# A change to a kernel

A Trainium2 kernel in raw Bass. Each change is traced through the code before it is run; then its result is given, and at the end why.

## The inputs

From the reference program:

~~~python
kernel_name = 'mk_seq_preln_d1_jaxref_r2_9c740d'
~~~

The reference program's inputs, by name, type and shape:

~~~text
L0_attn_x: float32 [8, 1024, 512]
L0_attn_W_DQ: float32 [512, 128]
L0_attn_W_UQ: float32 [128, 512]
L0_attn_W_QR: float32 [128, 256]
L0_attn_W_DKV: float32 [512, 128]
L0_attn_W_UK: float32 [128, 512]
L0_attn_W_UV: float32 [128, 512]
L0_attn_W_KR: float32 [512, 16]
L0_attn_W_O: float32 [512, 512]
L0_ffn_w_gate: float32 [1408, 512]
L0_ffn_w_up: float32 [1408, 512]
L0_ffn_w_down: float32 [512, 1408]
~~~

## The kernel

This version passes the check below. Parts that the changes do not touch are left out, as marked.

~~~python
from contextlib import ExitStack
import numpy as np
import concourse.bass as bass
from concourse import mybir
F32 = mybir.dt.float32
F32R = mybir.dt.float32r
I32 = mybir.dt.int32
U8 = mybir.dt.uint8
ALU = mybir.AluOpType
ACT = mybir.ActivationFunctionType
AX_X = mybir.AxisListType.X
P = 128
BANK = 512
S = 1024
D = 512
HEADS, DH, DR = 16, 32, 16
LAT = 128
DC = D // P
NI = 4
# ... lines 20 to 25 left out
SCALE = 1.0 / float(np.sqrt(np.float32(DH + DR)))
P_MAX = float(np.exp(CLIP * SCALE))
P_MIN = float(np.exp(-CLIP * SCALE))
def rope_tables():
# ... lines 30 to 32 left out
    reps = P // (DR // 2)
    turn = np.tile(np.concatenate([-sin, sin]), (P // DR, 1))
    planes = [np.tile(-sin, (reps, 1)), np.tile(cos, (reps, 1)), np.tile(sin, (reps, 1)), turn]
    return np.ascontiguousarray(np.stack(planes).astype(np.float32))
def own(eng, sem, count):
    eng.wait_ge(sem, count)
# ... lines 39 to 43 left out
SCALES_STEPS, ROUND_STEPS = 4, 3
# ... lines 45 to 48 left out
def fp4_scales(dve, x, amax, scale, inv, sem, base):
    dve.tensor_reduce(amax, blocks_of(x), AX_X, ALU.max, apply_absolute_value=True).then_inc(sem, 1)
    own(dve, sem, base + 1)
    dve.tensor_scalar(scale, amax, SIXTH * MAGIC, MIN_SCALE * MAGIC, ALU.mult, ALU.max).then_inc(sem, 1)
    own(dve, sem, base + 2)
    dve.reciprocal(inv, scale).then_inc(sem, 1)
    own(dve, sem, base + 3)
    dve.tensor_scalar(inv, inv, TIES, None, ALU.mult).then_inc(sem, 1)
CODE_ZERO = 64.0
CODE_STEP = float(2 ** 23)
CODES = 4
CONSTANT_BYTES = float(np.frombuffer(bytes([64] * CODES), np.float32)[0])
def fp4_half_scales(dve, x, amax, scale, inv, sem, base):
    dve.tensor_reduce(amax, blocks_of(x), AX_X, ALU.max, apply_absolute_value=True).then_inc(sem, 1)
    own(dve, sem, base + 1)
    dve.tensor_scalar(scale, amax, SIXTH / 2, MIN_SCALE / 2, ALU.mult, ALU.max).then_inc(sem, 1)
    own(dve, sem, base + 2)
    dve.reciprocal(inv, scale).then_inc(sem, 1)
    own(dve, sem, base + 3)
    dve.tensor_scalar(inv, inv, TIES / CODE_STEP, None, ALU.mult).then_inc(sem, 1)
def fp4_round(dve, y, big, tmp, sem, base):
    bits = big.bitcast(I32)
    dve.tensor_scalar(bits, bits, EXPONENT, TOP_MANTISSA, ALU.bitwise_and, ALU.bitwise_or).then_inc(sem, 1)
    own(dve, sem, base + 1)
    dve.scalar_tensor_tensor(out=tmp, in0=big, scalar=1.5, in1=y, op0=ALU.max, op1=ALU.add).then_inc(sem, 1)
    own(dve, sem, base + 2)
    dve.scalar_tensor_tensor(out=y, in0=big, scalar=1.5, in1=tmp, op0=ALU.max, op1=ALU.subtract,
# ... lines 76 to 83 left out
class Front:
    def __init__(self, nc, ctx, t):
        def sb(name, shape, dt=F32):
            return ctx.enter_context(nc.sbuf_tensor("sb_" + name, shape, dt, side="right"))
        def sem(name):
            return ctx.enter_context(nc.semaphore(name))
        self.kq_raw = sb("kq_raw", [P, 2, S])
        self.qr = sb("qr0", [P, S], F32R)
        self.kr_hi, self.kr_lo = (sb(f"kr_{x}0", [P, S], F32R) for x in ("hi", "lo"))
        self.v = sb("v0", [P, S // P, P])
# ... lines 94 to 98 left out
        self.piece_amax, self.piece_scale, self.piece_inv = (sb(f"piece_{x}", [P, WP // QB])
                                                             for x in ("amax", "scale", "inv"))
        self.bound = sb("bound", [P, P])
        self.ones = sb("ones", [P, DH])
        self.s_cst = sem("cst")
        self.raw_loaded = sem("raw_loaded")
        self.loaded = [sem(f"group_loaded{s}") for s in range(2)]
# ... lines 106 to 112 stand in the diff
        for s in range(2):
            for c in range(2):
                sp.dma_start(self.rq_v[s, c, b, :, :, cols], self.r_out[:, half, s, c]).then_inc(self.stored[half], 16)
# ... lines 116 to 121 left out
    def load_raw(self, sp, g):
        for k in range(2):
# ... lines 124 to 133 stand in the diff
    def load_values(self, sp, g, done, v):
        sp.dma_start(v[:], self.t["v"][g].rearrange("(k p) d -> p k d", p=P)).then_inc(done, 16)
def projections(nc, t, B, front):
    with ExitStack() as ctx:
        def sb(name, shape, dt=F32):
            return ctx.enter_context(nc.sbuf_tensor("sb_" + name, shape, dt))
        def sem(name):
            return ctx.enter_context(nc.semaphore(name))
# ... lines 142 to 148 left out
        kr_raw = sb("kr_raw", [P, DC, DR])
# ... lines 150 to 154 left out
        moments = sb("moments", [P, 4, 2])
        vareps = sb("vareps", [P, 4])
        negmean = sb("negmean", [P, 4])
        rstd = sb("rstd", [P, 4])
        shift = sb("shift", [P, 4])
# ... lines 160 to 164 left out
        rope = sb("rope", [P, 4, S])
        turned_kr = sb("turned_kr", [DR, 2, BANK])
# ... lines 167 to 183 left out
        s_rstd = sem("rstd_done")
# ... lines 185 to 202 left out
        kq_v = t["kq"].rearrange("k (b m i) p t -> k b (i p) m t", m=GROUPS, i=NI)
# ... lines 204 to 231 left out
        def _(sp):
# ... lines 233 to 266 left out
            def body(n, b, half, last):
# ... lines 268 to 273 left out
                for s in range(2):
                    for copy in range(2):
                        sp.dma_start(t["kr"][s, b * 2 + copy, :, cols],
                                     kr_out[0:DR, half, s, :]).then_inc(stored[half], 16)
# ... lines 278 to 296 left out
        def _(pool):
            pool.memset(mhalf[:], -0.5).then_inc(s_rstd, 1)
            pool.sem_inc(rope_lo, 2)
            pool.wait_ge(s_rstd, 1)
            def inverse_deviation(m):
# ... lines 302 to 304 left out
                pool.tensor_tensor(rstd[:], vareps[:], mhalf[:], ALU.pow).then_inc(s_rstd, 1)
                own(pool, s_rstd, m * 2 + 2)
                pool.tensor_tensor(shift[:], negmean[:], rstd[:], ALU.mult).then_inc(s_rstd, 1)
# ... lines 308 to 314 left out
            def body(n, b, half, last):
                for k, name in enumerate(("KR", "R")):
# ... lines 317 to 325 left out
                    pool.tensor_tensor(lo, a, hi, ALU.subtract).then_inc(rope_lo, 1)
# ... lines 327 to 330 left out
        def _(act):
            def normalise(m, u):
                act.wait_ge(s_rstd, m * 2 + 3)
                for s in range(2):
                    j = 2 * u + s
                    i = act.activation(xhat[:, u, s, :], xin[:, u, s, :], ACT.Identity, bias=shift[:, j:j + 1],
                                       scale=rstd[:, j:j + 1])
                i.then_inc(xin_free, 1)
# ... lines 339 to 342 left out
            def round_x(u, number, ring_slot):
                act.wait_ge(ps_ready, number + 1)
                src = ring[ring_slot][:].rearrange("p s (c q) -> p s c q", c=DC)
                dst = xt_hi[:, :, u * 256:(u + 1) * 256].rearrange("p c (s q) -> p s c q", s=2)
                for s in range(2):
                    i = act.copy(dst[:, s], src[:, s])
                i.then_inc(act_hi, 1)
# ... lines 350 to 356 left out
            def body(n, b, half, last):
                units = units_of(last)
                act.wait_ge(stored[half], b * STORES1 + STORES1)
                for name in units:
# ... lines 361 to 379 left out
                    if name == ("R" if last else "K1"):
                        act.wait_ge(rope_sum, n * 2 + 1)
                        act.copy(kr_out[0:DR, half, 0, :].bitcast(F32R), turned_kr[:, 0, :]).then_inc(rope_hi, 1)
# ... lines 383 to 387 left out
        def _(dve):
# ... lines 389 to 392 left out
            def row_stats(m):
# ... lines 394 to 399 left out
                for j in range(4):
                    dve.bn_aggr(moments[:, j, :], stats[:, j, :]).then_inc(s_stat, 1)
                own(dve, s_stat, m * 10 + 8)
                if not (isinstance(m, int) and m == 0):
                    dve.wait_ge(s_rstd, m * 2 + 1)
                dve.tensor_scalar(negmean[:], moments[:, :, 0], -1.0, None, ALU.mult).then_inc(s_stat, 1)
                dve.tensor_scalar(vareps[:], moments[:, :, 1], LN_EPS, None, ALU.add).then_inc(s_stat, 1)
            def rest_of_x(u, where, hi_count, free_count):
                dve.wait_ge(act_hi, hi_count)
                src = ring[where][:].rearrange("p s (c q) -> p s c q", c=DC)
                dst = xt_lo[:, :, u * 256:(u + 1) * 256].rearrange("p c (s q) -> p s c q", s=2)
                hi = xt_hi[:, :, u * 256:(u + 1) * 256].rearrange("p c (s q) -> p s c q", s=2)
                for s in range(2):
                    i = dve.tensor_tensor(dst[:, s], src[:, s], hi[:, s].bitcast(F32), ALU.subtract)
                i.then_inc(dve_free, 1)
                if u == 1:
                    own(dve, dve_free, free_count)
                    dve.sem_inc(xt_done, 1)
            row_stats(0)
            dve.wait_ge(s_whi, 1)
            dve.tensor_tensor(w_lo[:, 0:O_KR], w_raw[:, 0:O_KR], w_hi[:, 0:O_KR].bitcast(F32),
                              ALU.subtract).then_inc(s_wlo, 1)
# ... lines 422 to 425 left out
            for parity in range(2):
                dve.tensor_copy(krw[:, :, 8 * parity:8 * parity + 8], kr_raw[:, :, parity:DR:2]).then_inc(s_kr, 1)
                dve.tensor_copy(krw[:, :, 40 - 8 * parity:48 - 8 * parity], kr_raw[:, :, parity:DR:2]).then_inc(s_kr, 1)
# ... lines 429 to 433 left out
            dve.tensor_tensor(w_lo[:, O_KR:NW], w_raw[:, O_KR:NW], w_hi[:, O_KR:NW].bitcast(F32),
                              ALU.subtract).then_inc(s_wlo, 1)
# ... lines 436 to 438 left out
            def quantise_first(n):
# ... lines 440 to 444 left out
                dve.tensor_tensor(y, blocks_of(piece_in[:]), spread(piece_inv[:], WP // QB),
                                  ALU.mult).then_inc(piece_ready, 1)
            def quantise_rest(n):
                own(dve, piece_ready, n + 1)
                dve.tensor_scalar(piece_big[:], piece_y[:], MAGIC, None, ALU.mult).then_inc(piece_magic, 1)
# ... lines 450 to 452 left out
                dve.tensor_tensor(y, y, spread(piece_scale[:], WP // QB), ALU.mult).then_inc(piece_done, 1)
            def body(n, b, half, last):
                units = units_of(last)
                his = [u for u in HI1 if u in units]
                for name in units:
# ... lines 458 to 461 left out
                    if name[0] == "C":
                        k = int(name[1])
                        dve.wait_ge(act_hi, hi_count)
                        dve.tensor_tensor(c_lo[:, k], ps[:, 0], c_hi[:, k].bitcast(F32),
                                          ALU.subtract).then_inc(dve_free, 1)
                    elif name == "KR":
# ... lines 468 to 471 left out
                        dve.tensor_tensor(turned_kr[:, 1, :], ps[32:32 + DR, 0, :], rope[32:32 + DR, 3, pos],
                                          ALU.mult).then_inc(dve_free, 1)
                    elif name == "R":
# ... lines 475 to 479 left out
                        dve.tensor_tensor(turned[:, 1], ps[:, 1, :].unsqueeze(1).to_broadcast([P, 2, BANK]),
                                          rope[:, 0:2, pos], ALU.mult).then_inc(dve_free, 1)
                        if not last:
                            quantise_rest(n)
                    elif name[0] == "X":
                        rest_of_x(int(name[1]), slot(units, name), hi_count,
# ... lines 486 to 553 left out
            blocks(pe, body)
RING2 = 3
PROBS = 6
# ... lines 557 to 563 stand in the diff
TOTAL = "total"
DENOMS = [0, 1, 2, 3, 8, 9, 10, 11, TOTAL]
DENOMS_AT = {3: [0], 4: [1], 5: [2], 6: [3], 9: [8], 11: [9]}
# ... lines 567 to 576 left out
CHUNK = 2 * NI * S // P
class Ahead:
    def __init__(self, nc, ctx, t):
        def sb(name, shape, dt=F32):
            return ctx.enter_context(nc.sbuf_tensor("sb_" + name, shape, dt))
        def sem(name):
            return ctx.enter_context(nc.semaphore(name))
        self.ident = sb("ident3", [P, P])
        self.x1 = sb("x1", [P, 4, D])
# ... lines 586 to 611 left out
        self.inv_v = t["dinv"].rearrange("a p c -> (a p c)").rearrange("(b g i j q) -> b j i g q", g=GROUPS, i=NI, q=P,
# ... lines 613 to 621 left out
    def load_x(self, sp, b, j):
        i = j % 2
        b, j = (b + 1, j - TILES) if j >= TILES else (b, j)
        sp.dma_start(self.x1[:, j % 4, :], self.x_v[b, j]).then_inc(self.x_loaded[i], 16)
    def load_inverse(self, sp, b, j):
        b, j = (b + 1, j - TILES) if j >= TILES else (b, j)
        for i in range(NI):
            sp.dma_start(self.inv_in[i * DH:(i + 1) * DH],
                         self.inv_v[b, j, i].unsqueeze(0).to_broadcast([DH, GROUPS, P])).then_inc(self.inv_loaded, 16)
    def divide_tile(self, pool, i, inverses, loads):
# ... lines 632 to 634 left out
        pool.tensor_tensor(at, at, self.inv_in[:], ALU.mult).then_inc(self.at_divided, 1)
# ... lines 636 to 644 left out
def attention(nc, t, B, front, ahead):
    with ExitStack() as ctx:
        def sb(name, shape, dt=F32):
            return ctx.enter_context(nc.sbuf_tensor("sb_" + name, shape, dt))
        def sem(name):
            return ctx.enter_context(nc.semaphore(name))
# ... lines 651 to 653 left out
        split0 = [sb(f"{x}0", [P, S], F32R) for x in ("k_hi", "k_lo", "q_hi", "q_lo")]
        split1 = [sb(f"{x}1", [P, S], F32R) for x in ("k_hi", "k_lo", "q_hi", "q_lo")]
        low_probs = sb("probs", [P, PROBS - 2, NI, BANK])
# ... lines 657 to 659 left out
        qr = [front.qr, sb("qr1", [P, S], F32R)]
        kr_hi = [front.kr_hi, sb("kr_hi1", [P, S], F32R)]
        kr_lo = [front.kr_lo, sb("kr_lo1", [P, S], F32R)]
        v_sb = [front.v, sb("v1", [P, S // P, P])]
# ... lines 664 to 679 left out
        loaded = front.loaded
# ... lines 681 to 692 left out
        dn_v = t["dn"].rearrange("a p c -> (a p c)").rearrange("(g i q) -> g i q", i=NI, q=S)
# ... lines 694 to 706 left out
        def following(it2, s):
# ... lines 708 to 722 left out
        def _(sp):
            def load_raw(it2, s):
                g = it2 * 2 + s
                sp.wait_ge(raw_split, g * 2 + 2)
# ... lines 727 to 736 stand in the diff
                sp.wait_ge(w_done, it2 + 1)
                sp.dma_start(t["wq_all"][2 * B + it2], w_sb[:]).then_inc(w_stored, 16)
            def store(it2, s, half):
# ... lines 740 to 743 left out
                sp.dma_start(dn_v[it2 * 2 + s, :, half * BANK:(half + 1) * BANK],
                             d_sb[0:P:DH, :]).then_inc(d_stored[half], 16)
# ... lines 746 to 753 left out
            def body(it2, s, first, last):
                if not first:
                    store(*preceding(it2, s), 1)
                    if not last:
                        sp.wait_ge(pv_done, step_no(it2, s, 0) + PROBS)
                        load(*following(it2, s))
# ... lines 760 to 766 left out
                if last:
                    sp.dma_start(ahead.ident[:], t["ident"]).then_inc(ahead.s_id, 16)
                    sp.dma_start(ahead.x1[:], t["W_O"].rearrange("(c p) n -> p c n", p=P)).then_inc(ahead.s_wo, 16)
# ... lines 770 to 796 left out
        def _(pool):
            ahead.divide_tile(pool, 0, 16 * NI, 16)
        @block.scalar
        def _(act):
# ... lines 801 to 811 left out
            def exponentials(it2, s, k, first, between=None):
# ... lines 813 to 826 left out
                for pair in range(2):
                    act.wait_ge(sc_ready, number * 2 + (pair + 1))
                    act.activation(probs(k)[:, 2 * pair:2 * pair + 2, off:BANK],
                                   scores[(2 * k + pair) % RING2][:, :, off:BANK], ACT.Exp,
                                   scale=SCALE).then_inc(sc_free, 1)
# ... lines 832 to 844 left out
            def body(it2, s, first, last):
                for k in range(NS):
# ... lines 847 to 864 left out
                    if last and 7 <= k < 7 + GROUPS:
                        if k == 7:
                            act.wait_ge(ahead.s_wo, 16)
                        act.copy(ahead.wo_hi[:, k - 7], ahead.x1[:, k - 7]).then_inc(ahead.s_wo_hi, 1)
# ... lines 869 to 873 left out
        def _(dve):
# ... lines 875 to 903 left out
            def rest_of_raw(it2, s, k):
                dve.wait_ge(raw_rounded, it2 * 4 + (s * 2 + k + 1))
                dve.tensor_tensor((k_lo, q_lo)[k][s][:], kq_raw[:, k], (k_hi, q_hi)[k][s][:].bitcast(F32),
                                  ALU.subtract).then_inc(raw_split, 1)
# ... lines 908 to 911 left out
            def rest_of_wo(c):
                dve.wait_ge(ahead.s_wo_hi, c + 1)
                dve.tensor_tensor(ahead.wo_lo[:, c], ahead.x1[:, c], ahead.wo_hi[:, c].bitcast(F32),
                                  ALU.subtract).then_inc(ahead.s_wo_lo, 1)
            def body(it2, s, first, last):
# ... lines 917 to 920 left out
                for k in range(NS):
# ... lines 922 to 948 left out
                    elif k == 10 and s == 1:
                        add_sums(it2, s, 1)
                        own(dve, w_rounded, rounded + 2)
                        dve.scalar_tensor_tensor(out=w_sb[:], in0=w_big[:], scalar=1.5, in1=w_tmp[:], op0=ALU.max,
                                                 op1=ALU.subtract, reverse1=True).then_inc(w_rounded, 1)
                    elif k == 3:
# ... lines 955 to 957 left out
                        dve.tensor_scalar(w_inv[:], w_inv[:], TIES, None, ALU.mult).then_inc(w_scaled, 1)
# ... lines 959 to 976 left out
                    elif k == 11 and s == 0:
# ... lines 978 to 981 left out
                        dve.tensor_tensor(w, blocks_of(w_in[:]), spread(w_inv[:], WP // QB), ALU.mult).then_inc(w_y, 1)
                    elif k == 11:
                        own(dve, w_rounded, rounded + 3)
                        dve.tensor_tensor(w, w, spread(w_scale[:], WP // QB), ALU.mult).then_inc(w_done, 1)
# ... lines 986 to 989 left out
        def _(pe):
            pe.sem_inc(pv_done, PROBS)
            pe.wait_ge(s_cst, 3)
            for n in range(WARM_UP):
                pe.matmul(ps_d[0:DH, 0:DH], ones[:], bound[:, 0:DH], start=True, stop=True)
            def score(it2, s, k):
                number = step_no(it2, s, k)
                half, j, off = STEPS[k]
                if k == 0:
                    pe.wait_ge(loaded[s], it2 * LOADS2 + LOADS2)
# ... lines 1000 to 1002 left out
                rounds = [(k_hi, q_hi), (k_lo, q_hi), (k_hi, q_lo), (kr_hi, qr), (kr_lo, qr)]
                pe.wait_ge(sc_free, number * 2 + 2)
                for n, (key, query) in enumerate(rounds):
                    for i in range(NI):
                        rows = slice(DH * i, DH * i + DH)
# ... lines 1008 to 1011 left out
            def weigh(it2, s, k):
# ... lines 1013 to 1018 left out
                for i in range(NI):
                    rows = slice(DH * i, DH * i + DH)
# ... lines 1021 to 1023 left out
            def denominators(it2, s, k):
# ... lines 1025 to 1035 left out
                for i in range(NI):
                    mm = pe.matmul(ps_d[DH * i:DH * i + DH, off:BANK], ones[:], src[:, i, off:BANK], start=start,
# ... lines 1038 to 1040 left out
            def body(it2, s, first, last):
                for k in range(NS):
                    if k + 1 < NS:
                        score(it2, s, k + 1)
                    elif not last:
                        score(*following(it2, s), 0)
                    if k > 0:
                        weigh(it2, s, k - 1)
                    elif not first:
# ... lines 1050 to 1064 left out
TILES = S // P
UNROLL3 = 4
PREP_SLOTS = 7
# ... lines 1068 to 1074 stand in the diff
            return ctx.enter_context(nc.sbuf_tensor("sb_" + name, shape, dt))
        def sem(name):
            return ctx.enter_context(nc.semaphore(name))
        ring = [ctx.enter_context(nc.psum_tensor(f"p3_ring{i}", [P, 2, BANK], F32)) for i in range(RING3 - 1)]
        ring.append(ahead.ps_od)
        ident, x1, at_in, stage = ahead.ident, ahead.x1, ahead.at_in, ahead.stage
# ... lines 1081 to 1084 left out
        tiles = B * S // P
        bodies = tiles // UNROLL3
        xq = sb("xq", [P, D])
        x_big = sb("x_big", [P, D])
        xt_hi, xt_lo = (sb(f"xq_{x}", [P, DC, P], F32R) for x in ("hi", "lo"))
        last_o, last_d = xq, x_big
# ... lines 1091 to 1104 left out
        code_zero = sb("code_zero", [P, 1])
        ht_hi, ht_lo = (sb(f"ht_{x}", [P, FC, P], F32R) for x in ("hi", "lo"))
        stats = sb("stats3", [P, 6])
# ... lines 1108 to 1113 stand in the diff
        all_denoms = B * GROUPS * len(DENOMS)
        h_inv = sb("h_inv", [P, F // QB])
        h_scale = sb("h_scale", [P, 3 * (P // CODES)])
# ... lines 1117 to 1119 left out
        last_stored = sem("last_stored")
        ps_ready = sem("p3_ps_ready")
        ps_free = sem("p3_ps_free")
        ln_steps = sem("ln_steps")
        stats_seen = sem("stats_seen")
# ... lines 1125 to 1130 stand in the diff
        h_scaled = sem("h_scaled")
        h_y = sem("h_y")
        h_magic = sem("h_magic")
        h_round = sem("h_round")
# ... lines 1135 to 1137 left out
        constants = sem("ffn_constants")
# ... lines 1139 to 1150 left out
        def exists(q, r):
            return not isinstance(q, int) or 0 <= q * UNROLL3 + r < tiles
# ... lines 1153 to 1165 left out
        def count(q, r, each, plus=0):
            return q * (UNROLL3 * each) + (r * each + plus)
# ... lines 1168 to 1182 left out
        last_dn = t["dn"].rearrange("a p c -> (a p c)").rearrange("(g i q) -> g i q", i=NI, q=S)[B * GROUPS - 1, :, BANK:S]
# ... lines 1184 to 1206 left out
        def _(sp):
            def store(b, j):
# ... lines 1209 to 1212 left out
                sp.dma_start(out_v[b, j], x1[:, r % 4, :]).then_inc(stored[r % 4], 16)
            def by_blocks(sc):
                return sc.rearrange("c (a r) -> a c r", r=P // CODES)
            def store_x_scale(q, r):
                sp.wait_ge(x_turned_done, count(q, r, 1, 1))
                sp.dma_start(by_blocks(x_sc), x_turned[:]).then_inc(x_scale_stored, 16)
            def spread_x_scale(q, r):
                sp.wait_ge(x_scale_stored, count(q, r, 16, 16))
                sp.dma_start(x_spread[:], x_sc.unsqueeze(1).to_broadcast([P // CODES, CODES, P])
                             ).then_inc(x_spread_loaded, 16)
            def spread_h_scale(q, r, s):
                sp.wait_ge(h_turned_done, count(q, r, 3, s + 1))
                sp.dma_start(by_blocks(h_sc[s]), h_turned[:, s]).then_inc(h_scale_stored, 16)
                sp.wait_ge(h_scale_stored, count(q, r, 48, 16 * s + 16))
                if s < 2:
                    sp.dma_start(h_spread[s], h_sc[s].unsqueeze(1).to_broadcast([P // CODES, CODES, P])
                                 ).then_inc(h_spread_loaded[0], 16)
                else:
                    for c in range(3):
                        blocks = h_sc[s, c * P // QB:(c + 1) * P // QB]
                        sp.dma_start(h_spread[s][:, c, :], blocks.unsqueeze(1).to_broadcast([P // QB, QB, P])
                                     ).then_inc(h_spread_loaded[1], 16)
            sp.wait_ge(ahead.s_wo_lo, GROUPS)
            ahead.load_x(sp, 0, 0)
            for n in range(PREP_SLOTS, len(jobs)):
                earlier = [m for m in range(n) if slot_of(m) == slot_of(n)]
# ... lines 1239 to 1247 stand in the diff
                    sp.dma_start(t["at"][B * GROUPS - 1, :, BANK:S], last_o[:]).then_inc(last_stored, 16)
                    sp.wait_ge(d_copied, 1)
                    sp.dma_start(last_dn, last_d[0:P:DH, :]).then_inc(last_stored, 16)
            sp.wait_ge(ps_free, number(0, -1, "WO") + RING3 + 1)
            sp.wait_ge(last_stored, 32)
# ... lines 1253 to 1257 left out
            def body(b, j):
                q, r = b * HALF + j // UNROLL3, j % UNROLL3
                if exists(q, r + 2):
                    sp.wait_ge(stored[(r + 2) % 4], count(q, (r + 2) // 4 * 4, 4, 16))
                    ahead.load_x(sp, b, j + 2)
# ... lines 1263 to 1276 stand in the diff
                    sp.wait_ge(ahead.chunk_inverted, 2 * B)
                    ahead.store_chunk(sp, 2 * B - 1)
# ... lines 1279 to 1290 left out
            for i in range(4):
                sp.wait_ge(stored[i], 16 * (bodies + 1))
        @block.gpsimd
        def _(pool):
            pool.memset(mhalf[:], -0.5).then_inc(s_rstd, 1)
            pool.wait_ge(s_rstd, 1)
            pool.memset(code_zero[:], CODE_ZERO).then_inc(constants, 1)
            pool.memset(h_scale[:, F // QB:], 1.0).then_inc(constants, 1)
            for i in range(4):
                pool.sem_inc(stored[i], 16)
            def divide(q, r):
                ahead.divide_tile(pool, r % 2, count(q, r, 16 * NI, 16 * NI), count(q, r // 2 * 2, 8, 16))
            def rest_of_attention(q, r):
                pool.wait_ge(at_rounded, count(q, r, 1, 1))
                pool.tensor_tensor(at_lo[:], at_in[:, r % 2], at_hi[:].bitcast(F32), ALU.subtract).then_inc(at_rest, 1)
# ... lines 1306 to 1311 stand in the diff
                pool.wait_ge(h_scaled, count(q, r, 3 * SCALES_STEPS, (s + 1) * SCALES_STEPS))
                pool.tensor_tensor(x, x, spread(h_inv[:, a // QB:b // QB], (b - a) // QB), ALU.mult).then_inc(h_y, 1)
            def rest_of_x(q, r):
                pool.wait_ge(x_hi, count(q, r, 1, 1))
                pool.tensor_tensor(xt_lo[:], x_values, xt_hi[:].bitcast(F32), ALU.subtract).then_inc(x_rest, 1)
            def rest_of_hidden(q, r, j):
                a, b = HT_CHUNKS[j]
                pool.wait_ge(ht_rounded, count(q, r, 2, j + 1))
                pool.tensor_tensor(ht_lo[:, a:b], values(j), ht_hi[:, a:b].bitcast(F32), ALU.subtract).then_inc(ht_rest, 1)
            divide(0, 1)
            inverse_deviation(0, 0)
            rest_of_attention(0, 1)
            rest_of_x(0, 0)
# ... lines 1325 to 1346 stand in the diff
        @block.scalar
        def _(act):
            def round_attention(q, r):
                act.wait_ge(ahead.at_divided, count(q, r, 1, 1))
# ... lines 1351 to 1358 stand in the diff
            def magic_h(q, r, s):
                a, b = SLICES[s]
                act.wait_ge(h_y, count(q, r, 3, s + 1))
                if not (flags(q, r)[0] and s < 2):
                    act.wait_ge(h_round, count(q, r, 3 * ROUND_STEPS, (s - 1) * ROUND_STEPS))
                act.mul(h_big[:, h_slot(r, s), 0:b - a], h[:, a:b], MAGIC).then_inc(h_magic, 1)
# ... lines 1365 to 1368 left out
            def code_x(q, r):
                act.wait_ge(x_chain, count(q, r, X_STEPS, X_STEPS))
                act.activation(x_codes[:].bitcast(U8), xq[:], ACT.Identity, bias=code_zero[:],
                               scale=CODE_STEP).then_inc(x_coded, 1)
            def code_hidden(q, r, s):
                a, b = SLICES[s]
                act.wait_ge(h_round, count(q, r, 3 * ROUND_STEPS, (s + 1) * ROUND_STEPS))
                if s < 2:
                    out, codes = h_codes[s].bitcast(U8), h[:, a:b]
                else:
                    out = bytes_of(h_codes[s])[:, 0:(b - a) // P]
                    codes = h[:, a:b].rearrange("p (c q) -> p c q", q=P)
                act.activation(out, codes, ACT.Identity, bias=code_zero[:], scale=CODE_STEP).then_inc(h_coded, 1)
            def round_x(q, r, it):
                act.wait_ge(ps_free, number(*it, "XT") + RING3 + 1)
                act.copy(xt_hi[:], x_values).then_inc(x_hi, 1)
            def round_hidden(q, r, j):
                a, b = HT_CHUNKS[j]
                act.wait_ge(ps_free, number(q, r, f"HT{j}") + RING3 + 1)
                act.copy(ht_hi[:, a:b], values(j)).then_inc(ht_rounded, 1)
            def round_job(n):
                act.wait_ge(turned, n + 1)
                act.copy(split_at(n)[0], job_out(n)).then_inc(hi, 1)
            act.wait_ge(constants, 2)
            act.wait_ge(ahead.pv_done, all_weighed)
            act.wait_ge(ahead.denoms_done, all_denoms)
            act.copy(last_d[:], ring[3][:, 1]).then_inc(d_copied, 1)
            for n in range(GATE_JOBS):
                round_job(n)
                if n == 0:
                    act.copy(last_o[:], ring[3][:, 0]).then_inc(o_copied, 1)
# ... lines 1400 to 1418 stand in the diff
                        round_job(n)
# ... lines 1420 to 1442 stand in the diff
                code_hidden(q, r, 2)
            iterations(act, body)
            for j in range(2):
                round_hidden(bodies - 1, UNROLL3, j)
        @block.vector
        def _(dve):
# ... lines 1449 to 1452 left out
            def residual(q, r, it):
                ps = read_out(*it, "WO")
                dve.wait_ge(ahead.x_loaded[r % 2], count(q, r // 2 * 2, 8, 16))
                x = x1[:, r % 4, :]
                dve.tensor_tensor(x, ps[:, 0, :], x, ALU.add).then_inc(ps_free, 1)
                own(dve, ps_free, number(*it, "WO") + RING3 + 1)
                dve.bn_stats(stats[:], x).then_inc(ln_steps, 1)
                own(dve, ln_steps, count(q, r, 3, 1))
                dve.sem_inc(stats_seen, 1)
                dve.bn_aggr(moments[:], stats[:]).then_inc(ln_steps, 1)
                own(dve, ln_steps, count(q, r, 3, 2))
# ... lines 1464 to 1480 stand in the diff
                return dve.scalar_tensor_tensor(out=out, in0=bytes_of(words)[:, 0:out.shape[1]],
                                                scalar=CODE_ZERO, in1=scales, op0=ALU.subtract, op1=ALU.mult)
            def shared(scales):
                return scales.unsqueeze(1).to_broadcast([P, CODES, P])
            def decode_x(q, r, it):
                dve.wait_ge(x_spread_loaded, count(q, r, 16, 16))
                words = read_out(*it, "XT")[:, 0, 0:P]
                decode(x_values, words, shared(x_spread[:])).then_inc(ps_free, 1)
            def hidden(q, r, s):
                a, b = SLICES[s]
                ps = ring[where(q, r, f"G{s}")]
                dve.wait_ge(silu_done, count(q, r, 3, s + 1))
                dve.tensor_tensor(h[:, a:b], ps[:, 1, 0:b - a], h[:, a:b], ALU.mult).then_inc(ps_free, 1)
                own(dve, ps_free, number(q, r, f"G{s}") + RING3 + 1)
                n = slice(a // QB, b // QB)
                fp4_half_scales(dve, h[:, a:b], amax[:, 0:(b - a) // QB], h_scale[:, n], h_inv[:, n], h_scaled,
                                count(q, r, 3 * SCALES_STEPS, s * SCALES_STEPS))
                dve.transpose(h_turned[:, s], h_scale[:, s * P // CODES:(s + 1) * P // CODES]).then_inc(h_turned_done, 1)
            def round_hidden(q, r, s):
                a, b = SLICES[s]
                dve.wait_ge(h_magic, count(q, r, 3, s + 1))
                fp4_round(dve, h[:, a:b], h_big[:, h_slot(r, s), 0:b - a], h[:, a:b], h_round,
                          count(q, r, 3 * ROUND_STEPS, s * ROUND_STEPS))
            def decode_hidden(q, r, j):
                dve.wait_ge(h_spread_loaded[j], count(q, r - 1, (32, 48)[j], (32, 48)[j]))
                ps = read_out(q, r, f"HT{j}")
                if j == 0:
                    for s in range(2):
                        i = decode(h_values[:, CODES * s:CODES * s + CODES], ps[:, 0, s * P:s * P + P],
                                   shared(h_spread[s]))
                else:
                    i = decode(rest_q, ps[:, 0, 0:P], h_spread[2])
                i.then_inc(ps_free, 1)
            def result(q, r):
                ps = read_out(q, r + 1, "DN")
                x = x1[:, r % 4, :]
                dve.tensor_tensor(x, ps[:, 0, :], x, ALU.add).then_inc(ps_free, 1)
            def rest_of_job(n):
                d_hi, d_lo = split_at(n)
                dve.wait_ge(hi, n + 1)
                dve.tensor_tensor(d_lo, job_out(n), d_hi.bitcast(F32), ALU.subtract).then_inc(lo, 1)
            dve.wait_ge(constants, 2)
            dve.tensor_tensor(at_lo[:], at_in[:, 0], at_hi[:].bitcast(F32), ALU.subtract).then_inc(at_rest, 1)
            for n in range(GATE_JOBS):
# ... lines 1525 to 1536 stand in the diff
                first = flags(q, r)[0]
                if following:
                    residual(q, r + 1, (q, r))
                if exists(q, r - 1):
                    decode_hidden(q, r, 0)
                if first:
                    for n in range(GATE_JOBS, 24):
                        rest_of_job(n)
                if following:
                    x_to_y(q, r + 1)
# ... lines 1547 to 1569 stand in the diff
                if first:
                    dve.wait_ge(ahead.chunk_loaded, 16 * 2 * B)
                    ahead.invert_chunk(dve)
            iterations(dve, body)
            for j in range(2):
                decode_hidden(bodies - 1, UNROLL3, j)
            result(bodies - 1, 3)
        @block.tensor
        def _(pe):
# ... lines 1579 to 1582 left out
            def project(q, r, it):
                ps = start(*it, "WO")
                pe.wait_ge(at_rest, count(q, r, 1, 1))
# ... lines 1586 to 1591 left out
            def gate_up(q, r, s):
                a0, b0 = SLICES[s]
                ps = start(q, r, f"G{s}")
                if s == 0:
                    pe.wait_ge(x_rest, count(q, r, 1, 1))
# ... lines 1597 to 1608 left out
            def turn_x(q, r, it):
                ps = start(*it, "XT")
                pe.wait_ge(x_coded, count(q, r, 1, 1))
                pe.transpose(ps[:, 0, 0:P], x_codes[:], ident[:]).then_inc(ps_ready, 1)
            def turn_hidden(q, r, j):
                ps = start(q, r, f"HT{j}")
                pe.wait_ge(h_coded, count(q, r - 1, 3, 2 + j))
# ... lines 1616 to 1618 left out
            def down(q, r):
                ps = start(q, r + 1, "DN")
                pe.wait_ge(ht_rest, count(q, r, 2, 2))
# ... lines 1622 to 1640 left out
            pe.wait_ge(ahead.s_id, 16)
            pe.wait_ge(ahead.s_wo_lo, GROUPS)
            for n in range(GATE_JOBS):
# ... lines 1644 to 1650 stand in the diff
                following = exists(q, r + 1)
                if following:
                    project(q, r + 1, (q, r))
                for s in range(3):
                    if s < 2 and exists(q, r - 1):
                        turn_hidden(q, r, s)
                    gate_up(q, r, s)
                if following:
                    turn_x(q, r + 1, (q, r))
                if exists(q, r - 1):
# ... lines 1661 to 1665 left out
def latent_attention_block(nc, x, w_dq, w_uq, w_qr, w_dkv, w_uk, w_uv, w_kr, w_o, w_all, ident, rope, out):
    B = x.shape[0]
    def scratch(name, shape):
# ... lines 1669 to 1675 stand in the diff
             h_sc=scratch("h_sc", (3, P // CODES, P)), wq_all=scratch("wq_all", w_all.shape))
    with ExitStack() as ctx:
# ... lines 1678 to 1704 left out
~~~

## The check

Each version is built for the chip and then run in the instruction-level simulator with its race detector on. The run must end, and the outputs must be finite and agree with the reference within bounds. A version can fail by a data race, a semaphore race, a deadlock, NaN or inf, wrong values, a read of memory that it has not written, or a refusal by the build. The simulator fills memory that was never written with NaN and refuses most reads of bytes that still belong to an earlier tile.

## Change 1, to the kernel above

~~~diff
--- before.py
+++ after.py
@@ -106,7 +106,7 @@
         self.stored = [sem(f"stored{h}") for h in range(2)]
         self.piece_stored = sem("piece_stored")
         self.t = t
-        self.rq_v = t["rq"].rearrange("s (b h) (c f) t -> s c b h f t", h=HEADS, c=2)
+        self.rq_v = t["rq"].rearrange("(b h) s (c f) t -> s c b h f t", h=HEADS, c=2)
         self.v_v = t["v"].rearrange("(b g) (t p) d -> b t p g d", g=GROUPS, p=P)
     def store_rope(self, sp, b, half):
         cols = slice(half * BANK, (half + 1) * BANK)
@@ -124,10 +124,8 @@
             sp.dma_start(self.kq_raw[:, k], self.t["kq"][k, bass.ds(g * NI, NI)].rearrange("i p t -> (i p) t")
                          ).then_inc(self.raw_loaded, 16)
     def load_queries(self, sp, g, done, qr):
-        for i in range(NI):
-            for hl in range(2):
-                sp.dma_start(qr[DH * i + DR * hl:DH * i + DR * hl + DR].bitcast(F32),
-                             self.t["rq"][hl, g * NI + i]).then_inc(done, 16)
+        sp.dma_start(qr[:].bitcast(F32), self.t["rq"][bass.ds(g * NI, NI)].rearrange("i s f t -> (i s f) t")
+                     ).then_inc(done, 16)
     def load_key(self, sp, hl, it2, done, kr):
         sp.dma_start(kr[:].bitcast(F32), self.t["kr"][hl, it2].unsqueeze(0).to_broadcast([P // DR, DR, S])
                      ).then_inc(done, 16)
@@ -557,7 +555,7 @@
 HALF = S // BANK
 STEPS = [(half, j, max(0, P * (j - 4 * half))) for half in range(HALF) for j in range(4 * half + 4)]
 NS = len(STEPS)
-LOADS2 = 11 * 16
+LOADS2 = 4 * 16
 SUMS = [(4, 5), (6, 7)]
 TOTAL_STEP = NS - 1
 WARM_UP = 32
@@ -727,10 +725,10 @@
                 front.load_raw(sp, g)
             def load(it2, s):
                 g = it2 * 2 + s
-                front.load_queries(sp, g, loaded[s], qr[s])
                 for hl, kr in enumerate((kr_hi, kr_lo)):
                     front.load_key(sp, hl, it2, loaded[s], kr[s])
                 front.load_values(sp, g, loaded[s], v_sb[s])
+                front.load_queries(sp, g, loaded[s], qr[s])
             def load_piece(it2):
                 sp.dma_start(w_in[:], t["w_all"][2 * B + it2]).then_inc(w_loaded, 16)
             def store_piece(it2):
@@ -1068,7 +1066,7 @@
 GATE_JOBS = 2 * FC
 SLICES = [(0, 512), (512, 1024), (1024, F)]
 HT_CHUNKS = [(0, 8), (8, FC)]
-X_STEPS = 1 + SCALES_STEPS + 1 + ROUND_STEPS
+X_STEPS = SCALES_STEPS + 1 + ROUND_STEPS
 def feed_forward(nc, t, B, ahead):
     with ExitStack() as ctx:
         def sb(name, shape, dt=F32):
@@ -1108,6 +1106,7 @@
         moments = sb("moments3", [P, 2])
         vareps = sb("vareps3", [P, 1])
         rstd = sb("rstd3", [P, 1])
+        shift = sb("shift3", [P, 1])
         mhalf = sb("mhalf3", [P, 1])
         amax, x_scale, x_inv = (sb(f"x_{n}", [P, D // QB]) for n in ("amax", "scale", "inv"))
         all_weighed = PROBS + B * GROUPS * NS
@@ -1125,6 +1124,7 @@
         result_seen = sem("result_seen")
         s_rstd = sem("rstd3_done")
         x_chain = sem("x_chain")
+        x_normed = sem("x_normed")
         x_magic = sem("x_magic")
         x_hi = sem("x_hi")
         silu_done = sem("silu_done")
@@ -1239,9 +1239,9 @@
                 if earlier:
                     sp.wait_ge(turned, earlier[-1] + 1)
                 ahead.load_job(sp, n, slot(n))
-                if n == 15:
+                if n == 18:
                     store_x_scale(0, 0)
-                if n == 18:
+                if n == 20:
                     spread_x_scale(0, 0)
                 if n == 11:
                     sp.wait_ge(o_copied, 1)
@@ -1263,14 +1263,15 @@
                 if exists(q, r + 3):
                     sp.wait_ge(ps_free, number(q, r, "WO") + RING3 + 1)
                     ahead.load_tile(sp, b, j + 3)
+                if exists(q, r + 1):
+                    store_x_scale(q, r + 1)
+                    spread_x_scale(q, r + 1)
+                for s in range(2):
+                    spread_h_scale(q, r, s)
                 if exists(q, r + 3):
                     sp.wait_ge(ahead.at_divided, count(q, r, 1, 3))
                     ahead.load_inverse(sp, b, j + 3)
-                if exists(q, r + 1):
-                    store_x_scale(q, r + 1)
-                    spread_x_scale(q, r + 1)
-                for s in range(3):
-                    spread_h_scale(q, r, s)
+                spread_h_scale(q, r, 2)
                 if exists(q, r - 1):
                     store(b, j - 1)
                 if isinstance(b, int) and (b, j) == (0, 1):
@@ -1306,6 +1307,9 @@
             def inverse_deviation(q, r):
                 pool.wait_ge(ln_steps, count(q, r, 3, 3))
                 pool.tensor_tensor(rstd[:], vareps[:], mhalf[:], ALU.pow).then_inc(s_rstd, 1)
+                own(pool, s_rstd, count(q, r, 2, 2))
+                pool.scalar_tensor_tensor(out=shift[:], in0=moments[:, 0:1], scalar=-1.0, in1=rstd[:], op0=ALU.mult,
+                                          op1=ALU.mult).then_inc(s_rstd, 1)
             def hidden_y(q, r, s):
                 a, b = SLICES[s]
                 x = blocks_of(h[:, a:b])
@@ -1325,22 +1329,25 @@
             def body(q, r):
                 if exists(q, r + 1):
                     inverse_deviation(q, r + 1)
+                if exists(q, r - 1):
+                    if exists(q, r + 1):
+                        pool.wait_ge(x_chain, count(q, r + 1, X_STEPS, SCALES_STEPS + 1))
+                    rest_of_hidden(q, r - 1, 0)
+                hidden_y(q, r, 0)
+                pool.wait_ge(h_round, count(q, r, 3 * ROUND_STEPS, ROUND_STEPS))
+                if exists(q, r - 1):
+                    rest_of_hidden(q, r - 1, 1)
                 if exists(q, r + 2):
                     divide(q, r + 2)
-                if exists(q, r - 1):
-                    rest_of_hidden(q, r - 1, 0)
                 if flags(q, r)[0]:
                     pool.wait_ge(ps_ready, number(q, r, "G1") + 1)
                     pool.memset(h_codes[2], CONSTANT_BYTES).then_inc(constants, 1)
-                hidden_y(q, r, 0)
+                hidden_y(q, r, 1)
+                if exists(q, r + 1):
+                    rest_of_x(q, r + 1)
+                hidden_y(q, r, 2)
                 if exists(q, r + 2):
                     rest_of_attention(q, r + 2)
-                if exists(q, r - 1):
-                    rest_of_hidden(q, r - 1, 1)
-                hidden_y(q, r, 1)
-                hidden_y(q, r, 2)
-                if exists(q, r + 1):
-                    rest_of_x(q, r + 1)
             iterations(pool, body)
             for j in range(2):
                 rest_of_hidden(bodies - 1, 3, j)
@@ -1351,8 +1358,11 @@
                 if exists(q, r - 1):
                     act.wait_ge(ps_ready, number(q, r - 2, "WO") + 1)
                 act.copy(at_hi[:], at_in[:, r % 2]).then_inc(at_rounded, 1)
+            def normalise(q, r):
+                act.wait_ge(s_rstd, count(q, r, 2, 3))
+                act.activation(xq[:], x1[:, r % 4, :], ACT.Identity, bias=shift[:], scale=rstd[:]).then_inc(x_normed, 1)
             def magic_x(q, r):
-                act.wait_ge(x_chain, count(q, r, X_STEPS, 1 + SCALES_STEPS + 1))
+                act.wait_ge(x_chain, count(q, r, X_STEPS, SCALES_STEPS + 1))
                 if exists(q, r - 1):
                     act.wait_ge(x_rest, count(q, r, 1))
                 act.mul(x_big[:], xq[:], MAGIC).then_inc(x_magic, 1)
@@ -1400,19 +1410,25 @@
                 if n == 5:
                     round_attention(0, 1)
                 if n == 8:
+                    act.wait_ge(last_stored, 32)
+                    normalise(0, 0)
+                if n == 11:
                     magic_x(0, 0)
-                if n == 11:
+                if n == 14:
                     code_x(0, 0)
-                if n == 18:
+                if n == 20:
                     round_x(0, 0, (0, -1))
             def body(q, r):
                 first = flags(q, r)[0]
+                following = exists(q, r + 1)
+                if following:
+                    normalise(q, r + 1)
                 if exists(q, r - 1):
                     round_hidden(q, r, 0)
                 if first:
                     for n in range(GATE_JOBS, 25):
                         round_job(n)
-                if exists(q, r + 1):
+                if following:
                     magic_x(q, r + 1)
                 if first:
                     for n in range(25, FIRST_LATE):
@@ -1420,23 +1436,23 @@
                 silu_of(q, r, 0)
                 if exists(q, r - 1):
                     round_hidden(q, r, 1)
-                if exists(q, r + 1) and not first:
-                    code_x(q, r + 1)
                 if first:
                     for n in range(FIRST_LATE, len(jobs)):
                         round_job(n)
                         if n == 30:
                             code_x(q, r + 1)
+                magic_h(q, r, 0)
+                if following and not first:
+                    code_x(q, r + 1)
                 silu_of(q, r, 1)
-                magic_h(q, r, 0)
+                code_hidden(q, r, 0)
                 if exists(q, r + 2):
                     round_attention(q, r + 2)
                 silu_of(q, r, 2)
-                code_hidden(q, r, 0)
                 magic_h(q, r, 1)
+                if following:
+                    round_x(q, r + 1, (q, r))
                 magic_h(q, r, 2)
-                if exists(q, r + 1):
-                    round_x(q, r + 1, (q, r))
                 code_hidden(q, r, 1)
                 if first:
                     act.wait_ge(constants, 3)
@@ -1464,17 +1480,14 @@
                 dve.tensor_scalar(vareps[:], moments[:, 1:2], LN_EPS, None, ALU.add).then_inc(ln_steps, 1)
             def x_to_y(q, r):
                 n = count(q, r, X_STEPS)
-                dve.wait_ge(s_rstd, count(q, r, 1, 2))
-                dve.tensor_scalar(xq[:], x1[:, r % 4, :], moments[:, 0:1], rstd[:], ALU.subtract,
-                                  ALU.mult).then_inc(x_chain, 1)
-                own(dve, x_chain, n + 1)
-                fp4_half_scales(dve, xq[:], amax[:], x_scale[:], x_inv[:], x_chain, n + 1)
-                own(dve, x_chain, n + 1 + SCALES_STEPS)
+                dve.wait_ge(x_normed, count(q, r, 1, 1))
+                fp4_half_scales(dve, xq[:], amax[:], x_scale[:], x_inv[:], x_chain, n)
+                own(dve, x_chain, n + SCALES_STEPS)
                 dve.transpose(x_turned[:], x_scale[:]).then_inc(x_turned_done, 1)
                 x = blocks_of(xq[:])
                 dve.tensor_tensor(x, x, spread(x_inv[:], D // QB), ALU.mult).then_inc(x_chain, 1)
             def x_to_q(q, r):
-                n = count(q, r, X_STEPS, 2 + SCALES_STEPS)
+                n = count(q, r, X_STEPS, 1 + SCALES_STEPS)
                 dve.wait_ge(x_magic, count(q, r, 1, 1))
                 fp4_round(dve, xq[:], x_big[:], xq[:], x_chain, n)
             def decode(out, words, scales):
@@ -1525,12 +1538,11 @@
                 rest_of_job(n)
                 if n == 3:
                     residual(0, 0, (0, -1))
-                if n == 5:
-                    dve.wait_ge(last_stored, 32)
+                if n == 8:
                     x_to_y(0, 0)
-                if n == 9:
+                if n == 12:
                     x_to_q(0, 0)
-                if n == 17:
+                if n == 19:
                     decode_x(0, 0, (0, -1))
             def body(q, r):
                 following = exists(q, r + 1)
@@ -1547,23 +1559,23 @@
                 if first:
                     for n in range(24, FIRST_LATE):
                         rest_of_job(n)
+                if exists(q, r - 1):
+                    decode_hidden(q, r, 1)
                 hidden(q, r, 0)
                 if first:
                     for n in range(FIRST_LATE, 30):
                         rest_of_job(n)
                 if following:
                     x_to_q(q, r + 1)
-                if exists(q, r - 1):
-                    decode_hidden(q, r, 1)
                 if first:
                     for n in range(30, len(jobs)):
                         rest_of_job(n)
+                round_hidden(q, r, 0)
                 hidden(q, r, 1)
-                round_hidden(q, r, 0)
+                if following:
+                    decode_x(q, r + 1, (q, r))
                 hidden(q, r, 2)
                 round_hidden(q, r, 1)
-                if following:
-                    decode_x(q, r + 1, (q, r))
                 round_hidden(q, r, 2)
                 if exists(q, r - 1):
                     result(q, r - 1)
@@ -1644,7 +1656,7 @@
                 turn_weights(n)
                 if n == 3:
                     project(0, 0, (0, -1))
-                if n == 13:
+                if n == 16:
                     turn_x(0, 0, (0, -1))
             pe.wait_ge(lo, GATE_JOBS)
             def body(q, r):
@@ -1669,7 +1681,7 @@
         return nc.dram_tensor(name, shape, F32, kind="Internal").ap()
     t = dict(x=x, W_DQ=w_dq, W_UQ=w_uq, W_QR=w_qr, W_DKV=w_dkv, W_UK=w_uk, W_UV=w_uv, W_KR=w_kr, W_O=w_o,
              w_all=w_all, ident=ident, rope=rope, out=out,
-             kq=scratch("kq", (2, B * HEADS, DH, S)), rq=scratch("rq", (2, B * HEADS, DR, S)),
+             kq=scratch("kq", (2, B * HEADS, DH, S)), rq=scratch("rq", (B * HEADS, 2, DR, S)),
              kr=scratch("kr", (2, 2 * B, DR, S)), v=scratch("v", (B * GROUPS, S, P)),
              at=scratch("at", (B * GROUPS, P, S)), dn=scratch("dn", (2 * B, P, CHUNK)),
              dinv=scratch("dinv", (2 * B, P, CHUNK)), x_sc=scratch("x_sc", (P // CODES, P)),
~~~

### Trace

1. The diff, in order.
- `rq_v`, `rq` scratch: (2, B·HEADS, DR, S) becomes (B·HEADS, 2, DR, S). `load_queries` is one DMA. `LOADS2` goes 11·16 to 4·16, and the query load moves last.
- `X_STEPS` 9 to 8; new `shift`, `x_normed`; normalisation moves from DVE to ACT, `shift` made on Pool.
- SP prologue 15/18 to 18/20; SP body puts slices 0 and 1 before `load_inverse`.
- Pool body reordered, with waits on `x_chain` and `h_round`.
- ACT prologue shifted; ACT body reordered around `magic_h`, `code_x`, `code_hidden`, `round_x`.
- DVE body: `decode_hidden(q, r, 1)` goes before `hidden(q, r, 0)`; `decode_x` goes before `hidden(q, r, 2)`.
- PE prologue `turn_x` 13 to 16; the PE body is not altered.

2. Query layout. Old partition for (i, hl, f) is 32i + 16hl + f. The new rows `(i s f)` give 32i + 16s + f, 128 rows. The writer indexes `rq_v[s, c, b]` with shape (h=16, f=8, t), 128 rows from `r_out`. The same mapping results. DMAs per group: 1 query, 2 keys, 1 value = 4, matching `LOADS2`.

3. `s_rstd`. Memset gives 1, each tile adds 2. Tile 0: pow makes 2, `own` waits 2, shift makes 3, ACT waits 3. Tile 5: 12, then 13; ACT waits 5·2+3 = 13. Balanced. The Pool `scalar_tensor_tensor` has SBUF operands with an immediate scalar; no PSUM. The Trainium skill does not say whether Pool takes this form, so some build risk stays.

4. Can `shift`, `rstd` or `moments` be overwritten while read? Tile r+1's `bn_aggr` is in DVE's `residual`, issued after `x_to_y(r)`, which waited `x_normed` for tile r. That increment follows Pool's shift through `s_rstd`. Pool's next pow needs `ln_steps` of r+1. This closes on `dve.wait_ge(x_normed, count(q, r, 1, 1))`.

5. `xq` is `last_o`. `normalise(0, 0)` follows `act.wait_ge(last_stored, 32)`. SP issues those stores at n == 11, behind early `turned` counts and its waits for `o_copied` and `d_copied`. For later tiles, the previous readers of `xq` include ACT's `magic_x` and `code_x`; `code_x` waited for DVE's last step, and its `x_coded` reaches ACT's next `normalise` through PE's `turn_x`, DVE's `decode_x` and `residual`, and Pool's `s_rstd`.

6. `x_chain`: reduce, scale, reciprocal, inv = 4; multiply = 5; round 3 = 8. Base `n`, `own` at n+4, ACT at 5, round base n+5. Agrees with `X_STEPS` 8.

7. Prologue deadlock? DVE n=8 needs ACT after job 8; ACT n=11 needs DVE's step 8; DVE n=12 needs ACT's 11; ACT n=14 needs DVE's 12; PE n=16 needs ACT's 14. SP stores the x scales at 18 and spreads them at 20, before DVE's `decode_x` at 19 only if SP can run ahead; it has up to seven slots of lead by `PREP_SLOTS`. `slot_of` is left out. No cycle is shown.

8. Now the ring. PE's body, unchanged, issues WO(r+1), HT0, G0, HT1, G1, G2, XT(r+1), DN. `number` is left out, but it serves both `ps_ready` waits, such as `number(q, r, "G1") + 1`, and `ps_free` waits, so it must follow PE's order. Relative to WO = 0: HT0 1, G0 2, HT1 3, G1 4, G2 5, XT 6, DN 7. The old DVE released in that same order: WO, HT0, G0, HT1, G1, G2, XT, DN.

9. New DVE release order: WO, HT0, HT1, G0, G1, XT, G2, DN. Does any count now mean another event? Count releases k, ignoring the fixed RING3 offset and earlier bodies. After WO, HT0, HT1: k = 3. `hidden(q, r, 0)` then issues `dve.tensor_tensor(h[:, a:b], ps[:, 1, 0:b - a], h[:, a:b], ALU.mult).then_inc(ps_free, 1)`, whose completion makes k = 4. Its guard `own(dve, ps_free, number(q, r, f"G{s}") + RING3 + 1)` asks 2+1 = 3. HT1's decode already met that.

10. Is there another fence between this product and its reader? The next instruction is `fp4_half_scales`'s `tensor_reduce` over `h[:, a:b]`, with no wait of its own before it. `silu_done` precedes the product. So the reduce reads bytes the product writes, with nothing ordering them. The Trainium skill's vector page says the pipeline drain does not make a same-engine read-after-write safe without a semaphore, and measured stale tails.

11. Same question for G2. After WO, HT0, HT1, G0, G1, XT: k = 6. The product of slice 2 makes 7; `own` asks 5+1 = 6, met by `decode_x`. Unordered again. In the first tile there is no HT0, HT1 or DN, so G0 and G1 agree, but XT still goes ahead of G2: G2's guard is met by XT's release. With tile 0 the race is thus already at slice 2. G1 is exact in every tile: with a tile before and after, 5 releases, asks 5.

12. Other `ps_free` waits. PE's XT reuses G0's slot if four slots rotate. Its count can be met before G0 is released, but `pe.wait_ge(x_coded, ...)` follows `x_to_q`, which is issued and semaphore-chained after `hidden(0)`'s instructions. ACT's `round_hidden(1)` asks 4 releases and gets HT1 plus G0, late but reachable since `silu_of(q, r, 0)` precedes it. `round_x` asks 7, which includes G2; `silu_of(q, r, 2)` precedes it. Neither hangs. All increments are DVE's, in one order, so this is no contest of increments from different engines.

13. Pool's `h_round` wait for slice 0 needs DVE's `round_hidden(0)`, which needs ACT's `magic_h(0)`, which needs `hidden_y(0)`, issued ahead of that wait. `code_x` needs `x_to_q`, ahead of `round_hidden(0)` on DVE. DVE's `decode_x` needs XT, which needs `code_x` and PE's G2, neither dependent on `hidden(2)`. SP spreads x before it. No cycle found. SP's `load_inverse` needs Pool's `divide`, which is issued after `hidden_y(0)`.

14. Weighing. The certain fault is the pair of stale guards in `hidden`: slice 2 in every tile with a following one, slice 0 wherever a tile precedes. It is met in tile 0 on every schedule, as an unordered write and read of `h` on DVE. A builder refusal of the Pool instruction is the only earlier rival, and the possible one. The forecast is a data race on `h`.

Verdict before the run: it fails with a data race (chance of passing: 8 in 100).

### Result

The version was refused by the build.

~~~text
ValueError: I-6970: Engine Pool is invalid for TensorScalarPtr instruction. Must be DVE. A scalar_tensor_tensor runs only on the Vector engine (DVE), and the compiler refuses the program. Use nc.vector.scalar_tensor_tensor
  line 1695, in latent_attention_block: feed_forward(nc, t, B, ahead)
  line 1294, in feed_forward: @block.gpsimd
  line 1326, in _: inverse_deviation(0, 0)
  line 1311, in inverse_deviation: pool.scalar_tensor_tensor(out=shift[:], in0=moments[:, 0:1], scalar=-1.0, in1=rstd[:], op0=ALU.mult,
~~~

## Trying a fix

The build names line 1311, `pool.scalar_tensor_tensor(out=shift[:], ...)`, reached from `inverse_deviation(0, 0)` at line 1326, and says this instruction runs only on DVE. Step 3 left this as a risk. The change added the call; no other printed Pool call has this form. A repair must supply minus the mean times `rstd` without it. As in `projections`, DVE negates the mean and Pool multiplies by `tensor_tensor`. DVE can write the negated mean into `shift` itself: tile r+1 reaches that line only after `x_to_y(r)` waited for `x_normed`, so ACT has finished with the old `shift`. Its own semaphore `mean_negated` leaves the three counts of `ln_steps` and the two of `s_rstd` per tile untouched.

~~~diff
--- before.py
+++ after.py
@@ -1126,4 +1126,5 @@
         x_chain = sem("x_chain")
         x_normed = sem("x_normed")
+        mean_negated = sem("mean_negated")
         x_magic = sem("x_magic")
         x_hi = sem("x_hi")
@@ -1309,6 +1310,6 @@
                 pool.tensor_tensor(rstd[:], vareps[:], mhalf[:], ALU.pow).then_inc(s_rstd, 1)
                 own(pool, s_rstd, count(q, r, 2, 2))
-                pool.scalar_tensor_tensor(out=shift[:], in0=moments[:, 0:1], scalar=-1.0, in1=rstd[:], op0=ALU.mult,
-                                          op1=ALU.mult).then_inc(s_rstd, 1)
+                pool.wait_ge(mean_negated, count(q, r, 1, 1))
+                pool.tensor_tensor(shift[:], shift[:], rstd[:], ALU.mult).then_inc(s_rstd, 1)
             def hidden_y(q, r, s):
                 a, b = SLICES[s]
@@ -1478,4 +1479,5 @@
                 dve.bn_aggr(moments[:], stats[:]).then_inc(ln_steps, 1)
                 own(dve, ln_steps, count(q, r, 3, 2))
+                dve.tensor_scalar(shift[:], moments[:, 0:1], -1.0, None, ALU.mult).then_inc(mean_negated, 1)
                 dve.tensor_scalar(vareps[:], moments[:, 1:2], LN_EPS, None, ALU.add).then_inc(ln_steps, 1)
             def x_to_y(q, r):
~~~

Pool keeps only `tensor_tensor`, a form it already uses, so the build should get past this line. `mean_negated` rises once per tile and Pool waits for r+1 of them before it multiplies. One semaphore is new. The guards of steps 9 to 11 remain: `hidden` waits on `ps_free` counts that releases in another order already meet. With the refusal gone, a data race on `h` is likely to show. Chance of passing: 6 in 100.

The patched version failed with a data race.

~~~text
RaceCondition: Single-core race (core 0)
READ(sb_stage) without proper synchronization with prior op WRITE(sb_stage) which is DVE instruction #1566, but this READ is only synchronized with DVE instructions through #1565.
Prior Instruction I-8168 : DVE TensorTensor wait:S[silu_done]>=3 out=[dt.float32@sb_stage_set+1024:[[3584, 128], [1, 384]]] in=[dt.float32@p3_ring1_set+512:[[1024, 128], [1, 384]], dt.float32@sb_stage_set+1024:[[3584, 128], [1, 384]]] op=AluOpType.mult  update:S[p3_ps_free]++1
Current Instruction I-8170 : DVE TensorReduce wait:S[p3_ps_free]>=10 out=[dt.float32@sb_x_amax_set:[[32, 128], [1, 24]]] in=[dt.float32@sb_stage_set+1024:[[3584, 128], [16, 24], [1, 16]]] op=AluOpType.max axis=AxisListType.X apply_absolute_value=True  update:S[h_scaled]++1
~~~

### A second try, on top of the first

The first fault is gone and the hidden one shows. I-8168 is the slice 2 product: it waits for `silu_done` 3 and raises `p3_ps_free`. I-8170, the reduce of `fp4_half_scales`, waits for count 10. That is step 11: `decode_x` now releases XT before the G2 product, while `number` still ranks G2 first, so XT's release brings the count to 10 and the product makes 11. Step 9 finds the same slip for slice 0, where `decode_hidden(q, r, 1)` releases HT1 early. The guard must ask one more release in just these two cases. Changing it in `hidden` keeps the new DVE order, whereas a new PE order would touch the left-out `number`. Where a tile follows, PE's refill of G0's and G2's places stays behind `x_coded` and `h_coded`, which follow the guarded products.

~~~diff
--- before.py
+++ after.py
@@ -1507,5 +1507,6 @@
                 dve.wait_ge(silu_done, count(q, r, 3, s + 1))
                 dve.tensor_tensor(h[:, a:b], ps[:, 1, 0:b - a], h[:, a:b], ALU.mult).then_inc(ps_free, 1)
-                own(dve, ps_free, number(q, r, f"G{s}") + RING3 + 1)
+                early = 1 if (s == 0 and exists(q, r - 1)) or (s == 2 and exists(q, r + 1)) else 0
+                own(dve, ps_free, number(q, r, f"G{s}") + RING3 + 1 + early)
                 n = slice(a // QB, b // QB)
                 fp4_half_scales(dve, h[:, a:b], amax[:, 0:(b - a) // QB], h_scale[:, n], h_inv[:, n], h_scaled,
~~~

With a tile before, the releases WO, HT0, HT1, G0 make 4, and the slice 0 guard asks 2+1+1. Slice 2 is release 7 and asks 5+1+1; in tile 0 it asks 11. Each count is reached by the product itself, so no wait can hang. The `ps_free` waits of ACT still cover their decodes. The left-out `start` and buffer aliases, and the many reordered lines not yet reached by the run, keep a real risk. Chance of passing: 66 in 100.

The patched version passed the check.

The runs confirm both cures, though the passing version was not run on a chip. The slice 2 race was shown; the slice 0 guard was tested only together with it. The DVE reordering stays, and DVE makes one more small operation per tile. "The guard must ask one more release" is one way: a semaphore of its own would also do. The cover claimed for PE's refills rests on the left-out slot rotation, `number` and `start`.

## Why change 1 failed

A `scalar_tensor_tensor` belongs to the Vector engine, a rule that the build enforces at the first such call, before any order is tested.

The second rule is that a count taken from `number` names its release on `ps_free` only while as many of DVE's releases precede it as `number` ranks before it. A release moved ahead raises the count early, and `own` then lets the reduce start before the product has completed. Before the change DVE released in PE's order, so each guard in `hidden` named its own product. The run showed this for slice 2; slice 0 follows by the same count.

On a chip. The build refuses this version, so no program exists and nothing reaches a chip.

The trace in hindsight. Step 3 met the first fault and left it at "some build risk stays". Step 14 ranked that refusal as merely possible, below a race, although any refusal at build precedes any race, so its forecast of a data race was false for this version. The operands were checked for memory, but the opcode was not checked for its engine. The printed code gave a hint: before the change all printed `scalar_tensor_tensor` calls were on `dve`, and `projections` forms the same shift on Pool by `pool.tensor_tensor(shift[:], negmean[:], rstd[:], ALU.mult)` after DVE makes `negmean`.

Steps 9 to 11 found the second fault. Once the build passed, the run bore out step 11 in the first tile, slice 2. The slice 0 case of step 9 was not reached by a failing run, and the patched version mends both.

To carry over. When a change moves work to another engine, check each opcode against that engine before tracing its semaphores: a `scalar_tensor_tensor` on Pool is refused at build, before any race can show. When it reorders releases on a shared counter, recount every guard that takes a count for one particular release.
